# A change to a kernel

A Trainium2 kernel in raw Bass. Each change is traced through the code before it is run; then its result is given, and at the end why.

## The inputs

From the reference program:

~~~python
kernel_name = 'mk_prb_d2_jaxref_r4_139f95'
~~~

The reference program's inputs, by name, type and shape:

~~~text
L0_attn_x: float32 [4, 1024, 256]
L0_attn_W_qkv: float32 [256, 768]
L0_attn_b_qkv: float32 [768]
L0_attn_W_out: float32 [256, 256]
L0_attn_b_out: float32 [256]
L0_ffn_Wq: float32 [256, 256]
L0_ffn_routers: float32 [255, 256]
L0_ffn_leaf_keys: float32 [256, 256]
L0_ffn_leaf_values: float32 [256, 256]
L0_ffn_Wout_w: float32 [256, 256]
L0_ffn_Wout_b: float32 [256]
L1_attn_W_kqv: float32 [256, 768]
L1_attn_b_kqv: float32 [768]
L1_attn_W_o: float32 [256, 256]
L1_attn_b_o: float32 [256]
L1_ffn_router_w: float32 [256, 8]
L1_ffn_gate_w: float32 [8, 256, 256]
L1_ffn_up_w: float32 [8, 256, 256]
L1_ffn_down_w: float32 [8, 256, 256]
L1_ffn_shared_gate_w: float32 [256, 512]
L1_ffn_shared_up_w: float32 [256, 512]
L1_ffn_shared_down_w: float32 [512, 256]
~~~

## The kernel

This version passes the check below. Parts that the changes do not touch are left out, as marked.

~~~python
from contextlib import ExitStack
import concourse.bass as bass
from concourse import mybir
F32 = mybir.dt.float32
BF16 = mybir.dt.bfloat16
F32R = mybir.dt.float32r
ACT = mybir.ActivationFunctionType
ALU = mybir.AluOpType
AX = mybir.AxisListType
P = 128
B, T, D = 4, 1024, 256
N = B * T
NT = N // P
TB = T // P
KD = D // P
H, DK = 16, 16
NODE = 255
DEPTH = 8
E, ES = 8, 2
EA = E + ES
FF = 256
C = 512
NC_ = T // C
EPS = 1e-5
SCALE = 1.0 / DK ** 0.5
NEG = -1.0e30
LOWEST = -3.0e38
HP = 8
G4 = 4
NG = H // G4
PAIRS = [(0, 0), (0, 1), (1, 0), (1, 1), (0, 2), (2, 0)]
ROWS = len(PAIRS) * DK
ROWS_M = ROWS + 3
class Steps:
    def __init__(self, eng, sem):
        self.eng, self.sem, self.at, self.n, self.outer = eng, sem, 0, 0, []
    def did(self, instruction):
        instruction.then_inc(self.sem, 1)
        self.n += 1
        self.eng.wait_ge(self.sem, self.at + self.n)
    def enter(self, i, per):
        self.outer.append((self.at, self.n))
        self.at, self.n = self.at + self.n + i * per, 0
    def leave(self, count, per):
        assert self.n == per, (self.n, per)
        self.at, self.n = self.outer.pop()
        self.n += count * per
def spread(main, other):
    merged, k = [], 0
    for i, item in enumerate(main):
        merged.append(item)
        upto = len(other) * (i + 1) // len(main)
        merged += other[k:upto]
        k = upto
    return merged
steps = [(qc, kt) for qc in range(NC_) for kt in range(4 * (qc + 1))]
units = [(hh, i, part) for half in range(2) for hh in range(G4) for i in range(4 * half, 4 * half + 4)
         for part in range(1 + half)]
NS_, NU = len(steps), len(units)
AT = NU // 8
ALONE = NU // 2
AHEAD = NU // 4
KQ_ORDER = [0, 2, 1, 3]
NV = NC_ * EA
NQ = 2 * NV
def outputs(first, end):
    return [(e, 0, j - lag) for j in range(first, end + 1) for e, lag in (("O1", 0), ("O3", 1), ("O2", 0), ("O4", 1))
            if first <= j - lag < end]
def attention_order():
    def both_halves(kind, g):
        return [(kind, g, 0), (kind, g, 1)]
    first = NU // 3
    order = [("A", 0, u) for u in range(first)] + [("N", 0, 0), ("NT", 0, 0)]
    order += [("A", 0, u) for u in range(first, ALONE)] + [("R", 0, 0)]
    early = outputs(0, TB // 2)
    pending = None
    for g in range(NG):
        todo = [("A", g + 1, u) for u in range(NU)] if 0 < g < NG - 1 else []
        if g == 0:
            todo = [("A", 0, u) for u in range(ALONE, NU)]
        order += [("S0", g, 0), ("S1", g, 0)]
        transpose = []
        for t in range(NS_):
            found, todo = todo[:AT], todo[AT:]
            if found and not todo and found[0][1] > g:
                found += both_halves("N", g + 1)
            turn = g == 0 and t == 3
            more = t + 1 < NS_ and not turn
            order += found[0:2] + [("S0", g, t + 1)] * more + found[2:3] + [("S1", g, t + 1)] * more
            order += found[3:4] + [("PV", g, t)] + found[4:]
            if pending:
                order.append(pending)
                pending = None
            order += transpose
            transpose = both_halves("NT", g + 1) if ("N", g + 1, 1) in found else []
            if g + 1 == NG and t >= 5:
                order += early[:3]
                del early[:3]
            if t + 1 == NS_ or steps[t + 1][0] != steps[t][0]:
                order.append(("CE", g, steps[t][0]))
                pending = ("CT", g, steps[t][0])
            if turn:
                todo = [("A", 1, u) for u in range(NU)]
                order += [("N", 0, 1), *todo[:2], ("NT", 0, 1), *todo[2:6], ("RT", 0, 0), *todo[6:AHEAD],
                          ("S0", 0, 4), ("S1", 0, 4)]
                todo = todo[AHEAD:]
            if g == 0 and t == 0:
                order.append(("STATS", 0, 0))
        order += transpose
    return order + early + [pending] + outputs(TB // 2, TB)
def tile_order():
    order = [(e, 0) for e in ("T0", "T1", "T1L", "T2", "T3")]
    for j in range(TB):
        back, more = j > 0, j + 1 < TB
        for e in ("H0", "H1", "K0", "H2", "T0", "K0L", "H3", "K1", "H4", "K1A", "T1", "H5", "T1L", "H6",
                  "T2", "H7", "H8", "T3", "H9", "H10"):
            if e[0] == "H":
                order.append((e, j))
            elif e[0] == "K" and back:
                order.append((e, j - 1))
            elif e[0] == "T" and more:
                order.append((e, j + 1))
    return order + [(e, TB - 1) for e in ("K0", "K0L", "K1", "K1A")]
def expert_order():
    order = []
    for q in range(NQ + 2):
        for e, lag in (("G", 0), ("X", 1), ("U", 0), ("D", 2), ("M", 0)):
            if 0 <= q - lag < NQ:
                order.append((e, q - lag))
    return order
ATTENTION, TILES, EXPERTS = attention_order(), tile_order(), expert_order()
BOTH = spread(EXPERTS, TILES)
USES = [e for e in TILES if e[0] in ("T1", "T2", "T3", "K0", "K1")]
TILE_USE = {e: n for n, e in enumerate(USES)}
LAST_READ = {"T1": "xlow_ready", "T2": "half_ready", "T3": "tanh_done", "K0": "clow_ready", "K1": "x2_done"}
OWN = [(HP, HP + (H - HP + 1) // 2), (HP + (H - HP + 1) // 2, H)]
SHARE = [(0, 3), (3, 6), (6, HP)]
def a_bank(g, u):
    if g == 0 and u < ALONE:
        return (0, 1, 3, 4, 5, 6)[u % 6], 5
    return u % 2, 1
def output_banks(u):
    if u <= TB // 2:
        return 0, 1, u
    return (0, 3)[u % 2], (1, 4)[u % 2], u - 1
def q_span(qc, kt):
    first = max(qc * C, kt * P)
    return first, (qc + 1) * C - first
def build(nc, x, w_qkv, b_qkv, w_out, b_out0, wq, routersT, leafT, woutT, wout_b, w_kqv, b_kqv, b_kq, w_o,
          b_o, router_w, w_gate, w_up, w_down, out):
    ctx = ExitStack()
    with ctx:
        def sb(name, shape, dt=F32):
            return ctx.enter_context(nc.sbuf_tensor(name, shape, dt))
        xs = sb("xs", [P, NT, D])
        wqkv_r = sb("wqkv_r", [P, 2, KD, 3 * D], F32R)
        rq_r = sb("rq_r", [P, 2, KD, D], F32R)
        wout_r = sb("wout_r", [P, 2, KD, D], F32R)
        lw_r = sb("lw_r", [P, 2, KD, D], F32R)
        wkqv_r = sb("wkqv_r", [P, 2, KD, 3 * D], F32R)
        wo_r = sb("wo_r", [P, 2, KD, D], F32R)
        rw_r = sb("rw_r", [P, 2, KD, E], F32R)
        rw_s = sb("rw_s", [P, KD, E])
        bias_r = sb("bias_r", [2, 6 * D], F32R)
        BQKV, BOUT, BV, BO = 0, 3 * D, 4 * D, 5 * D
        ones_r = sb("ones_r", [2, P], F32R)
        bkq = sb("bkq", [P, 4])
        ident = sb("ident", [P, P])
        identb = sb("identb", [P, P], BF16)
        mask_n = sb("mask_n", [P, P], BF16)
        mask_t = sb("mask_t", [P, P], BF16)
        one = sb("one", [P, 1])
        pause = sb("pause", [P, 1])
        idle = sb("idle", [P, 3])
        half = sb("half", [P, TB])
        st = sb("st", [P, 2 * TB, 6])
        mv = sb("mv", [P, 2 * TB, 2])
        var = sb("var", [P, 2 * TB])
        rstd = sb("rstd", [P, 2 * TB])
        xbT = sb("xbT", [P, 2, KD, T], F32R)
        nmp = sb("nmp", [P, G4, TB, 2])
        nm = sb("nm", [P, TB, G4])
        nmr = sb("nmr", [P, TB, G4])
        nmb = sb("nmb", [P, TB, G4], BF16)
        ns = sb("ns", [P, TB, 3, G4])
        rc = sb("rc", [P, G4, G4])
        LG = sb("LG", [P, TB, E])
        LP = sb("LP", [P, TB, E])
        CMB = sb("CMB", [P, TB, E])
# ... lines 190 to 194 left out
        AREA = 26944
# ... lines 196 to 198 left out
        def take(shape, dt=F32, rows=P):
            words = 1
            for n in shape:
                words *= n
            if dt == BF16:
                words //= 2
            pieces.append(nc.alloc_sbuf_tensor_at(f"piece{len(pieces)}", [rows, *shape], dt, offset=base + 4 * free[0]))
            free[0] += (words + 7) // 8 * 8
            assert free[0] <= AREA, free[0]
            return pieces[-1][(slice(None),) * (1 + len(shape))]
        parts = take([4, 3, T], BF16)
        QS = [take([G4, T], BF16) for _ in range(2)]
        KS = [take([G4, T], BF16) for _ in range(2)]
        rest_at, free[0] = free[0], 0
        QS.append(take([G4, T], BF16))
        KS.append(take([G4, T], BF16))
        assert free[0] <= 4 * 3 * T // 2
        free[0] = 4 * 3 * T // 2 + G4 * T // 2
        cT = [take([2, KD, P], F32R) for _ in range(2)]
        free[0] = rest_at
        pt_at = free[0]
        PT = [take([G4, C]) for _ in range(2)]
        vaug = take([TB, H, 32])
        ctxN = take([TB, D])
        CA = take([C])
        NR = take([T], BF16, rows=3 * G4)
        cT8 = take([T], rows=E)
        free[0] = pt_at
        XF = [take([C]) for _ in range(2)]
        RR = take([C])
# ... lines 229 to 232 left out
        SG = [take([C]) for _ in range(2)]
        HS = [take([C]) for _ in range(2)]
        HF = [take([C]) for _ in range(2)]
        h_at = free[0]
        HR = [take([2, C], F32R) for _ in range(4)]
        tiles_at = free[0]
        free[0] = h_at
        YT = take([KD, NC_, C])
        free[0] = tiles_at
        prod = take([H, H, DK])
        qkv = [take([H, 3, DK]) for _ in range(2)]
        gates = [take([D]) for _ in range(2)]
        xn = [take([D]) for _ in range(2)]
        xnT = [take([2, KD, P], F32R) for _ in range(2)]
        att = take([H, H])
        prob = take([H, H])
        mx = take([H])
        sums = take([H])
        ctx0 = [take([H, DK]) for _ in range(2)]
        tree = [take([2 ** l]) for l in range(1, DEPTH)]
        leaf = [take([D // 2, 2]) for _ in range(2)]
        clT = [take([2, 4, P], F32R) for _ in range(2)]
        free[0] = 0
        wq_s, rT_s, lT_s, wwT_s = (take([KD, D]) for _ in range(4))
        wqkv_s, wkqv_s = (take([KD, 3 * D]) for _ in range(2))
        wout_s, wo_s = (take([KD, D]) for _ in range(2))
        eraw = [take([KD, 3 * FF]) for _ in range(2)]
        ehl = [take([2, KD, 3 * FF], F32R) for _ in range(2)]
        assert free[0] <= tiles_at
        free[0] = tiles_at
        braw = take([7 * D], rows=1)
        blow = take([6 * D], F32R, rows=1)
        plain_ones = take([C], rows=ES)
        PS = ctx.enter_context(nc.psum_tensor("PS", [P, 8, C], F32))
        ACC, TILE = 3, 7
        scr_parts = nc.dram_tensor("scr_parts", (4, P, 3, T), BF16).ap()
        scr_ones = nc.dram_tensor("scr_ones", (3 * G4, T), BF16).ap()
        scr_cmb = nc.dram_tensor("scr_cmb", (EA, T), F32).ap()
        scr_w = nc.dram_tensor("scr_w", (EA, P, 2, KD, 3 * FF), F32).ap()
        s = {name: ctx.enter_context(nc.semaphore(name)) for name in (
            "folds_loaded x_loaded others_loaded wqkv_loaded w_loaded const_done fold_done high_done low_done rest_done brow_loaded "
            "bsum_ready blow_ready bias_ready ones_stored consts_ready eraw0 eraw1 ehigh_done elow0 elow1 e_stored0 e_stored1 "
            "d_step p_step "
            "var_ready rstd_ready xn_ready xT_done xhigh_ready xlow_ready half_ready proj1_done "
            "proj2_done qkv_ready tanh_done gate_ready mulp_done part_reduced shifted probs_ready "
            "leaf_ready ctx_ready backT_done chigh_ready clow_ready out_done x2_done "
            "aug_ready ln_ready lnT_done bhigh_ready blow2_ready kq_done kq_evac parts_ready "
            "parts_stored v_done v_evac lshifted lprobs_ready cmb_ready cmbT_done cmbT_ready "
            "cmb_stored stack0 stack1 stack2 neg0 neg1 neg2 a_scored a_maxed ns_ready nsT_done nr_ready "
            "s_scored p_ready pv_done c_evac ctxT_done cn_done woT_done wohigh_ready wolow_ready "
            "wo_done wo_added "
            "ew0 ew1 ec0 ec1 gu_done silu_done hs_ready hf_ready hhigh_ready hlow_ready y_done "
            "y_evac yT_done y_added stored").split()}
        stack, neg = [s["stack0"], s["stack1"], s["stack2"]], [s["neg0"], s["neg1"], s["neg2"]]
        eraw_loaded = [s["eraw0"], s["eraw1"]]
        elow_done = [s["elow0"], s["elow1"]]
        e_stored = [s["e_stored0"], s["e_stored1"]]
        ew, ec = [s["ew0"], s["ew1"]], [s["ec0"], s["ec1"]]
        def W(eng, name, b, per, c):
            if c > 0:
                eng.wait_ge(s[name] if isinstance(name, str) else name, b * per + c)
        block = ctx.enter_context(nc.Block())
        @block.sync
        def _(sp):
            xv = x.rearrange("(n p) d -> p n d", p=P)
            wv = lambda w: w.rearrange("(k p) n -> p k n", p=P)
            row = lambda a: a.rearrange("(o n) -> o n", o=1)
            sp.dma_start(xs[:, 0:TB, :], xv[:, 0:TB, :]).then_inc(s["x_loaded"], 16)
            for dst, src in ((wq_s, wq), (rT_s, routersT), (lT_s, leafT), (wwT_s, woutT)):
                sp.dma_start(dst, wv(src)).then_inc(s["folds_loaded"], 16)
            sp.wait_ge(s["consts_ready"], 1)
            sp.dma_start(scr_ones, NR).then_inc(s["ones_stored"], 16)
            for c in range(NC_):
                sp.dma_start(scr_cmb[E:EA, c * C:(c + 1) * C], plain_ones).then_inc(s["ones_stored"], 16)
            for o, src in ((0, b_qkv), (3 * D, b_out0), (6 * D, wout_b), (5 * D, b_o)):
                sp.dma_start(braw[:, o:o + src.shape[0]], row(src)).then_inc(s["brow_loaded"], 16)
            sp.dma_start(braw[:, 4 * D:5 * D], row(b_kqv)[:, 2 * D:3 * D]).then_inc(s["brow_loaded"], 16)
            sp.dma_start(wqkv_s, wv(w_qkv)).then_inc(s["wqkv_loaded"], 16)
            for dst, src in ((wout_s, w_out), (wkqv_s, w_kqv), (wo_s, w_o), (rw_s[:, :, :], router_w)):
                sp.dma_start(dst, wv(src)).then_inc(s["w_loaded"], 16)
            sp.dma_start(bkq[:, :], b_kq).then_inc(s["w_loaded"], 16)
            for e in range(EA + 1):
                if e < EA:
                    if e >= 2:
                        sp.wait_ge(elow_done[e % 2], e // 2)
                    for o, w in enumerate((w_gate, w_up, w_down)):
                        sp.dma_start(eraw[e % 2][:, :, o * FF:(o + 1) * FF], wv(w[e])).then_inc(eraw_loaded[e % 2], 16)
                if e == 1:
                    for i in range(1, B):
                        sp.dma_start(xs[:, i * TB:(i + 1) * TB, :], xv[:, i * TB:(i + 1) * TB, :]).then_inc(s["others_loaded"], 16)
                if e >= 1:
                    sp.wait_ge(elow_done[(e - 1) % 2], (e - 1) // 2 + 1)
                    sp.dma_start(scr_w[e - 1], ehl[(e - 1) % 2].bitcast(F32)).then_inc(e_stored[(e - 1) % 2], 16)
            def attention(b):
                def store_parts(n):
                    W(sp, "parts_ready", b, 8, 4 * n + 4)
                    for blk in KQ_ORDER[2 * n:2 * n + 2]:
                        sp.dma_start(scr_parts[blk], parts[:, blk, :, :]).then_inc(s["parts_stored"], 16)
                def load_stack(g):
                    if g % 2 == 0:
                        W(sp, "parts_stored", b, 64, 32 * (g // 2) + 32)
                    W(sp, "pv_done", b, NG * NS_, NS_ * (g - 2))
                    p0 = (g % 2) * G4 * DK
                    for dst, base, side in ((KS, 0, 1), (QS, 2, 0)):
                        for r, pair in enumerate(PAIRS):
                            src = scr_parts[base + g // 2, p0:p0 + G4 * DK, pair[side], :]
                            sp.dma_start(dst[g % 3][r * DK:(r + 1) * DK, :, :],
                                         src.rearrange("(h d) t -> d h t", d=DK)).then_inc(stack[g % 3], 16)
                    if g < 3:
                        sp.dma_start(KS[g][ROWS:ROWS_M, :, :], scr_ones.rearrange("(p h) t -> p h t", h=G4)).then_inc(stack[g], 16)
                def load_neg(g):
                    for c in range(2):
                        W(sp, "nr_ready", b, 2 * NG, 2 * g + c + 1)
                        t = slice(c * C, (c + 1) * C)
                        for p in range(3):
                            sp.dma_start(QS[g % 3][ROWS + p:ROWS + p + 1, :, t], NR[p * G4:(p + 1) * G4, t]).then_inc(neg[g % 3], 16)
                store_parts(0)
                load_stack(0)
                load_stack(1)
                store_parts(1)
                load_neg(0)
                W(sp, "cmbT_ready", b, 2, 2)
                sp.dma_start(scr_cmb[0:E, :], cT8).then_inc(s["cmb_stored"], 16)
                load_stack(2)
                load_neg(1)
                load_stack(3)
                load_neg(2)
                load_neg(3)
            def load_cb(e, slot):
                src = scr_cmb[bass.ds(e, 1), :].partition_broadcast(P).rearrange("p o t -> p (o t)")
                sp.dma_start(cb[slot], src).then_inc(ec[slot], 16)
            def experts(b):
                W(sp, "pv_done", b, NG * NS_, NG * NS_)
                W(sp, "cmb_stored", b, 16, 16)
                for e in range(2):
                    load_cb(e, e)
                for e in range(2, EA):
                    W(sp, "hf_ready", b, NQ, 4 * (e - 1))
                    load_cb(e, e % 2)
                W(sp, "y_added", b, TB, TB)
                ov = out.rearrange("(b n p) d -> b p n d", p=P, b=B)
                sp.dma_start(ov[bass.ds(b, 1), :, :, :].rearrange("o p n d -> p (o n) d"),
                             xs[:, bass.ds(b * TB, TB), :]).then_inc(s["stored"], 16)
            for slot in range(2):
                sp.wait_ge(e_stored[slot], 16 * (EA // 2))
            with sp.Fori(0, B - 1) as b:
                attention(b)
                experts(b)
            attention(B - 1)
            experts(B - 1)
            sp.wait_ge(s["stored"], B * 16)
        @block.gpsimd
        def _(pool):
            G = nc.gpsimd
            step = Steps(pool, s["p_step"])
            step.did(G.memset(ident[:, :], 0.0))
            step.did(G.affine_select(out=ident[:, :], in_=ident[:, :], compare_op=ALU.not_equal, fill=1.0,
                                     base=0, pattern=[[-1, P]], channel_multiplier=1))
            G.memset(NR, 1.0)
            step.did(G.memset(plain_ones, 1.0))
            G.tensor_scalar(ones_r[:, :], plain_ones[:, 0:P], 1.0, None, ALU.mult).then_inc(s["consts_ready"], 1)
# ... lines 394 to 402 left out
            def power(n, sl):
                pool.wait_ge(s["var_ready"], n)
                lo = sl * TB
                G.tensor_tensor(rstd[:, lo:lo + TB], var[:, lo:lo + TB], half[:, :], ALU.pow).then_inc(s["rstd_ready"], 1)
            def tile(kind, j, bt):
# ... lines 408 to 421 left out
                for l in levels:
# ... lines 423 to 428 left out
                    if l == DEPTH - 1:
                        W(pool, "backT_done", bt, TB, j - 1)
                    to = leaf[sl] if l == DEPTH - 1 else tree[l].rearrange("p (n c) -> p n c", c=2)
                    step.did(G.tensor_tensor(to[:, :, 1], tree[l - 1], g[:, m - 1:2 * m - 1], ALU.mult))
                    i = G.tensor_tensor(to[:, :, 0], tree[l - 1], to[:, :, 1], ALU.subtract)
                    if l < DEPTH - 1:
                        step.did(i)
                    else:
                        i.then_inc(s["leaf_ready"], 1)
                if 6 <= h < 6 + len(SHARE):
# ... lines 439 to 446 left out
            def expert(kind, q, b):
# ... lines 448 to 450 left out
                e, c = divmod(v, 2)
                if q % 4 == 2 and 2 <= e + 1 < EA:
                    W(pool, "y_done", b, NQ, 4 * e)
                    rest(2)
                    load_weights(e + 1)
                if v % 2 == 0 and q % 2 == 0:
                    W(pool, ec[e % 2], b, 16 * 5, 16 * (e // 2 + 1))
                W(pool, "hs_ready", b, NQ, q + 1)
                W(pool, "hlow_ready", b, NQ, q - 1)
                G.tensor_tensor(HF[q % 2], HS[q % 2], cb[e % 2][:, c * C:(c + 1) * C], ALU.mult).then_inc(s["hf_ready"], 1)
            def rest(i):
                G.tensor_tensor(idle[:, i:i + 1], one[:, :], one[:, :], ALU.mult)
            def load_weights(e):
                G.dma_start(ww[e % 2], scr_w[e]).then_inc(ew[e % 2], 16)
            def both(b, events):
                for kind, n in events:
                    if kind[0] in "THK":
                        tile(kind, n, b + 1)
                    else:
                        expert(kind, n, b)
            def start(b):
                W(pool, "ln_ready", b, TB, 1)
                rest(0)
                G.memset(vaug[:, :, :, DK:32], 1.0).then_inc(s["aug_ready"], 1)
                W(pool, "pv_done", b, NG * NS_, 3 * NS_)
                rest(1)
                for e in range(2):
                    load_weights(e)
# ... lines 479 to 481 left out
            for kind, j in TILES:
                tile(kind, j, 0)
                if kind == "H9" and j < EA // 2:
                    pool.wait_ge(s["ehigh_done"], 2 * j + 2)
                    G.tensor_tensor(ehl[1][:, 1, :, :], eraw[1], ehl[1][:, 0, :, :].bitcast(F32), ALU.subtract).then_inc(elow_done[1], 1)
# ... lines 487 to 500 left out
        def _(dve):
            V = nc.vector
            step = Steps(dve, s["d_step"])
            def low(to, whole, high):
                return V.tensor_tensor(to, whole, high.bitcast(F32), ALU.subtract)
            def norm_stats(tile0, sl, first=0):
                lo = sl * TB
                V.memset(pause[:, :], 0.0)
                for j in range(first, TB):
                    i = V.bn_stats(st[:, lo + j, :], xs[:, tile0 + j, :])
                step.did(i)
                V.memset(pause[:, :], 0.0)
                for j in range(TB):
                    i = V.bn_aggr(mv[:, lo + j, :], st[:, lo + j, :])
                step.did(i)
                V.tensor_scalar(var[:, lo:lo + TB], mv[:, lo:lo + TB, 1], EPS, None, ALU.add).then_inc(s["var_ready"], 1)
# ... lines 517 to 532 left out
                def scores(a, z):
                    return V.tensor_tensor(prod[:, a:z, :, :], q[:, a:z, :].unsqueeze(2).to_broadcast([P, z - a, H, DK]),
                                           k.unsqueeze(1).to_broadcast([P, z - a, H, DK]), ALU.mult)
                def values(a, z):
                    return V.tensor_tensor(prod[:, a:z, :, :], prob[:, a:z, :].unsqueeze(2).to_broadcast([P, z - a, DK, H]),
                                           v.rearrange("p g d -> p d g").unsqueeze(1).to_broadcast([P, z - a, DK, H]), ALU.mult)
                def summed(a, z):
                    return V.tensor_reduce(att[:, a:z, :], prod[:, a:z, :, :], AX.X, ALU.add)
# ... lines 541 to 588 left out
            def expert(kind, q, b):
                if kind == "M":
                    W(dve, "silu_done", b, NQ, q + 1)
                    W(dve, "gu_done", b, 2 * NQ, 2 * q + 2)
                    W(dve, "hf_ready", b, NQ, q - 1)
                    V.tensor_tensor(HS[q % 2], SG[q % 2], PS[:, (2 * q + 1) % 3, :], ALU.mult).then_inc(s["hs_ready"], 1)
                elif kind == "X":
                    W(dve, "hhigh_ready", b, NQ, q + 1)
                    low(HR[q % 4][:, 1, :], HF[q % 2], HR[q % 4][:, 0, :]).then_inc(s["hlow_ready"], 1)
            def both(b, events):
                for kind, n in events:
                    if kind[0] in "THK":
                        tile(kind, n, b + 1)
                    else:
                        expert(kind, n, b)
                for j in range(TB):
                    W(dve, "yT_done", b, TB, j + 1)
                    V.tensor_tensor(xs[:, b * TB + j, :], PS[:, j % 2, 0:D], xs[:, b * TB + j, :], ALU.add).then_inc(s["y_added"], 1)
            def attention(b, more):
                dve.wait_ge(s["x2_done"], b * TB + TB)
                norm_stats(b * TB, 1, TB - 1)
# ... lines 610 to 626 left out
                for kind, g, u in ATTENTION:
                    if kind == "A":
                        hh, i, part = units[u]
                        w = min(C, (i + 1) * P - part * C)
                        W(dve, "a_scored", b, NG * NU, g * NU + u + 1)
                        V.tensor_reduce(nmp[:, hh, i, part:part + 1], PS[:, a_bank(g, u)[0], 0:w], AX.X, ALU.max).then_inc(s["a_maxed"], 1)
                    elif kind == "N":
                        W(dve, "a_maxed", b, NG * NU, NU // 3 if (g, u) == (0, 0) else (g + 1) * NU)
                        W(dve, "nsT_done", b, 2 * NG, 2 * g - 1 + u)
                        i = slice(4 * u, 4 * u + 4)
                        step.did(V.tensor_reduce(nm[:, i, :].rearrange("p i h -> p h i"), nmp[:, :, i, :], AX.X, ALU.max))
# ... lines 638 to 642 left out
                        V.tensor_copy(ns[:, i, 1, :], nmb[:, i, :])
                        V.tensor_tensor(ns[:, i, 2, :], nmr[:, i, :], nmb[:, i, :], ALU.subtract).then_inc(s["ns_ready"], 1)
                    elif kind == "STATS":
                        if more:
                            norm_stats((b + 1) * TB, 0)
                    elif kind == "R":
# ... lines 649 to 666 left out
                    elif kind == "CT":
                        k = 2 * g + u
                        W(dve, "ctxT_done", b, 2 * NG, k + 1)
                        got = PS[:, 2, :].rearrange("p (q h e) -> p q h e", q=4, h=G4)
                        step.did(V.reciprocal(rc[:, :, :], got[:, :, :, DK]))
                        V.tensor_tensor(ctxN[:, 4 * u:4 * u + 4, g * G4 * DK:(g + 1) * G4 * DK].rearrange("p q (h d) -> p q h d", d=DK),
                                        got[:, :, :, 0:DK], rc[:, :, :].unsqueeze(3).to_broadcast([P, 4, G4, DK]),
                                        ALU.mult).then_inc(s["cn_done"], 1)
                    elif kind == "O2":
# ... lines 676 to 681 left out
            def low_xb(b, j):
                W(dve, "bhigh_ready", b, TB, j + 1)
                t = slice(j * P, (j + 1) * P)
                low(xbT[:, 1, :, t], PS[:, 4 + j % 2, 0:D].rearrange("p (k t) -> p k t", k=KD), xbT[:, 0, :, t]).then_inc(s["blow2_ready"], 1)
            dve.wait_ge(s["rstd_ready"], 1)
            marks = [i for i, e in enumerate(TILES) if e[0] in ("H1", "H8")][:EA]
            for i, (kind, j) in enumerate(TILES):
                tile(kind, j, 0)
                if (kind, j) == ("H4", 0):
# ... lines 691 to 693 left out
                    i_low.then_inc(s["rest_done"], 1)
                if i in marks and marks.index(i) % 2 == 0:
                    e = marks.index(i)
                    dve.wait_ge(s["ehigh_done"], e + 1)
# ... lines 698 to 711 left out
        def _(act):
            A = nc.scalar
# ... lines 714 to 741 left out
            def expert(kind, q, b):
                if kind == "G":
                    W(act, "gu_done", b, 2 * NQ, 2 * q + 1)
                    W(act, "hs_ready", b, NQ, q - 1)
                    A.activation(SG[q % 2], PS[:, (2 * q) % 3, :], ACT.Silu).then_inc(s["silu_done"], 1)
                elif kind == "X":
                    W(act, "hf_ready", b, NQ, q + 1)
                    W(act, "y_done", b, NQ, q - 3)
                    A.copy(HR[q % 4][:, 0, :], HF[q % 2]).then_inc(s["hhigh_ready"], 1)
            def both(b, events):
                for kind, n in events:
                    if kind[0] in "THK":
                        tile(kind, n, b + 1)
                    else:
                        expert(kind, n, b)
                W(act, "y_done", b, NQ, NQ)
                A.copy(YT[:, 0, :, :], PS[:, ACC:ACC + 2, :])
                A.copy(YT[:, 1, :, :], PS[:, ACC + 2:ACC + 4, :]).then_inc(s["y_evac"], 1)
            def attention(b):
                for j in range(TB):
                    W(act, "lnT_done", b, TB, j + 1)
                    A.copy(xbT[:, 0, :, j * P:(j + 1) * P], PS[:, 4 + j % 2, 0:D].rearrange("p (k t) -> p k t", k=KD)).then_inc(s["bhigh_ready"], 1)
                for u in range(8):
                    W(act, "kq_done", b, 8, u + 1)
                    W(act, "parts_ready", b, 8, u - 1)
                    blk = KQ_ORDER[u // 2]
                    c = u % 2
                    A.activation(XF[u % 2], PS[:, u % 4, :], ACT.Identity, bias=bkq[:, blk:blk + 1])
                    A.activation(parts[:, blk, 0, c * C:(c + 1) * C], PS[:, u % 4, :], ACT.Identity,
                                 bias=bkq[:, blk:blk + 1]).then_inc(s["kq_evac"], 1)
                for j in range(TB):
                    W(act, "v_done", b, TB, j + 1)
                    if j == 0:
                        W(act, "aug_ready", b, 1, 1)
                    A.copy(vaug[:, j, :, 0:DK], PS[:, 4 + j % 2, 0:D].rearrange("p (h d) -> p h d", d=DK))
                    A.copy(LG[:, j, :], PS[:, 4 + j % 2, D:D + E]).then_inc(s["v_evac"], 1)
                for kind, g, u in ATTENTION:
                    if kind == "NT":
                        W(act, "nsT_done", b, 2 * NG, 2 * g + u + 1)
                        if u == 0 and g > 0:
                            W(act, neg[g - 1], b, 96 * (1 + (g == 1)), 96)
                        A.copy(NR[:, u * C:(u + 1) * C], PS[0:3 * G4, 2, :]).then_inc(s["nr_ready"], 1)
                    elif kind == "R":
                        W(act, "lshifted", b, 1, 1)
                        A.activation(LP[:, :, :], LP[:, :, :], ACT.Exp).then_inc(s["lprobs_ready"], 1)
                    elif kind == "RT":
                        for c in range(2):
                            W(act, "cmbT_done", b, 2, c + 1)
                            A.copy(cT8[:, c * C:(c + 1) * C], PS[0:E, 2, :]).then_inc(s["cmbT_ready"], 1)
                    elif kind in ("S0", "S1"):
                        w, p = q_span(*steps[u])[1], int(kind[1])
                        if p == 0:
                            W(act, "pv_done", b, NG * NS_, g * NS_ + u - 1)
                        W(act, "s_scored", b, 2 * NG * NS_, 2 * (g * NS_ + u) + p + 1)
                        A.activation(PT[u % 2][:, 2 * p:2 * p + 2, 0:w], PS[:, 3 + 2 * p:5 + 2 * p, 0:w], ACT.Exp,
                                     scale=SCALE).then_inc(s["p_ready"], 1)
                    elif kind == "CE":
                        k = 2 * g + u
                        W(act, "pv_done", b, NG * NS_, g * NS_ + (4 if u == 0 else NS_))
                        W(act, "ctxT_done", b, 2 * NG, k)
                        A.copy(CA, PS[:, 7, :]).then_inc(s["c_evac"], 1)
                    elif kind == "O1":
                        W(act, "woT_done", b, TB, u + 1)
                        W(act, "wo_done", b, TB, u - 1)
                        A.copy(cT[u % 2][:, 0, :, :], PS[:, output_banks(u)[0], 0:D].rearrange("p (k t) -> p k t", k=KD)).then_inc(s["wohigh_ready"], 1)
            act.wait_ge(s["bsum_ready"], 1)
            A.copy(bias_r[0:1, :], braw[:, 0:6 * D]).then_inc(s["high_done"], 1)
            act.wait_ge(s["wqkv_loaded"], 16)
            A.copy(wqkv_r[:, 0, :, :], wqkv_s).then_inc(s["high_done"], 1)
            act.wait_ge(s["fold_done"], 1)
            A.copy(rq_r[:, 0, :, :], PS[:, 0:2, 0:D])
            A.copy(lw_r[:, 0, :, :], PS[:, 2:4, 0:D]).then_inc(s["high_done"], 1)
            marks = [i for i, e in enumerate(TILES) if e[0] in ("H0", "H7")][:EA]
            for i, (kind, j) in enumerate(TILES):
                tile(kind, j, 0)
                if (kind, j) == ("T3", 0):
                    act.wait_ge(s["w_loaded"], 5 * 16)
                    for r, w in ((wout_r, wout_s), (wkqv_r, wkqv_s), (wo_r, wo_s), (rw_r, rw_s[:, :, :])):
                        A.copy(r[:, 0, :, :], w).then_inc(s["high_done"], 1)
                if i in marks:
# ... lines 822 to 834 left out
        def _(pe):
            M = nc.tensor
            def three(to, left, right, start, stop=True, blocks=range(KD)):
                passes = [(k, a, z) for k in blocks for a, z in ((0, 0), (0, 1), (1, 0))]
                for n, (k, a, z) in enumerate(passes):
                    last = M.matmul(to, left(a, k), right(z, k), start=start and n == 0, stop=stop and n + 1 == len(passes))
                return last
            def bias(to, at, n):
                M.matmul(to, ones_r[:, :], bias_r[:, at:at + n], start=True, stop=False)
# ... lines 844 to 854 left out
            def tile(kind, j, bt):
# ... lines 856 to 866 left out
                elif kind in ("T2", "T3"):
                    left = lambda a, k: xnT[sl][:, a, k, :]
                    if kind == "T2":
                        W(pe, "xlow_ready", bt, TB, j + 1)
                        bias(PS[:, TILE, :], BQKV, C)
                        three(PS[:, TILE, :], left, lambda z, k: wqkv_r[:, z, k, 0:C], False).then_inc(s["proj1_done"], 1)
                    else:
                        bias(PS[:, TILE, 0:D], BQKV + C, D)
                        three(PS[:, TILE, 0:D], left, lambda z, k: wqkv_r[:, z, k, C:3 * D], False)
# ... lines 876 to 890 left out
            def expert(kind, q, b):
                v, f = divmod(q, 2)
                e, c = divmod(v, 2)
                if kind in ("G", "U"):
                    n = 2 * q + (kind == "U")
                    if kind == "G" and q == 4 * e:
                        W(pe, ew[e % 2], b, 16 * 5, 16 * (e // 2 + 1))
                    if n >= 3:
                        W(pe, "hs_ready" if (n - 3) % 2 else "silu_done", b, NQ, (n - 3) // 2 + 1)
                    o = (n % 2) * FF + f * P
                    three(PS[:, n % 3, :], lambda a, k: ww[e % 2][:, a, k, o:o + P], lambda z, k: xbT[:, z, k, c * C:(c + 1) * C],
                          True).then_inc(s["gu_done"], 1)
                elif kind == "D":
                    W(pe, "hlow_ready", b, NQ, q + 1)
                    for m in range(KD):
                        last = three(PS[:, ACC + 2 * m + c, :], lambda a, k: ww[e % 2][:, a, k, 2 * FF + m * P:2 * FF + (m + 1) * P],
                                     lambda z, k: HR[q % 4][:, z, :], e == 0 and f == 0, stop=e == EA - 1 and f == 1, blocks=[f])
                    last.then_inc(s["y_done"], 1)
            def both(b, events):
                for kind, n in events:
                    if kind[0] in "THK":
                        tile(kind, n, b + 1)
                    else:
                        expert(kind, n, b)
                W(pe, "y_evac", b, 1, 1)
                for j in range(TB):
                    W(pe, "y_added", b, TB, j - 1)
                    for m in range(KD):
                        last = M.transpose(PS[:, j % 2, m * P:(m + 1) * P], YT[:, m, j // 4, (j % 4) * P:(j % 4 + 1) * P], ident[:, :])
                    last.then_inc(s["yT_done"], 1)
            def attention(b):
# ... lines 922 to 942 left out
                for kind, g, u in ATTENTION:
                    Q, K = QS[g % 3], KS[g % 3]
                    if kind == "A":
                        hh, i, part = units[u]
                        w = min(C, (i + 1) * P - part * C)
                        if u == 0:
                            n = 16 * 2 * len(PAIRS)
                            W(pe, stack[g % 3], b, n + 16 + n * (g % 3 == 0), n + 16 + n * (g == 3))
                        if g == 0 and u == 0:
                            W(pe, "v_evac", b, TB, TB)
                        bank, later = a_bank(g, u)
                        W(pe, "a_maxed", b, NG * NU, g * NU + u - later)
                        diag = (i + 1) * P - part * C <= C
                        last = M.matmul(PS[:, bank, 0:w], Q[0:ROWS, hh, i * P:(i + 1) * P], K[0:ROWS, hh, part * C:part * C + w],
                                        start=True, stop=not diag)
                        if diag:
                            last = M.matmul(PS[:, bank, w - P:w], identb[:, :], mask_n[:, :], start=False, stop=True)
                        last.then_inc(s["a_scored"], 1)
                    elif kind == "NT":
                        W(pe, "ns_ready", b, 2 * NG, 2 * g + u + 1)
                        W(pe, "cn_done", b, 2 * NG, 2 * (g - 1) + 1)
                        if u == 1:
                            W(pe, "nr_ready", b, 2 * NG, 2 * g + 1)
                        for j in range(4):
                            last = M.transpose(PS[0:3 * G4, 2, j * P:(j + 1) * P], ns[:, 4 * u + j, :, :].rearrange("p a h -> p (a h)"), ident[:, :])
                        last.then_inc(s["nsT_done"], 1)
                    elif kind == "RT":
                        W(pe, "cmb_ready", b, 1, 1)
                        W(pe, "nr_ready", b, 2 * NG, 2)
                        for c in range(2):
                            W(pe, "cmbT_ready", b, 2, c)
                            for j in range(4):
                                last = M.transpose(PS[0:E, 2, j * P:(j + 1) * P], CMB[:, 4 * c + j, :], ident[:, :])
                            last.then_inc(s["cmbT_done"], 1)
                    elif kind in ("S0", "S1"):
                        qc, kt = steps[u]
                        q0, w = q_span(qc, kt)
                        p = int(kind[1])
                        if u == 0 and p == 0:
                            W(pe, neg[g % 3], b, 96 * (1 + (g % 3 == 0)), 48 if g == 0 else 96 * (g // 3 + 1))
                            if g == 0:
                                W(pe, "a_maxed", b, NG * NU, ALONE)
                        elif g == 0 and u == 4 and p == 0:
                            W(pe, neg[0], b, 2 * 96, 96)
                        W(pe, "p_ready", b, 2 * NG * NS_, 2 * (g * NS_ + u) + p - 1)
                        for hh in (2 * p, 2 * p + 1):
                            diag = q0 == kt * P
                            last = M.matmul(PS[:, 3 + hh, 0:w], K[0:ROWS_M, hh, kt * P:(kt + 1) * P], Q[0:ROWS_M, hh, q0:q0 + w],
                                            start=True, stop=not diag)
                            if diag:
                                last = M.matmul(PS[:, 3 + hh, 0:P], identb[:, :], mask_t[:, :], start=False, stop=True)
                        last.then_inc(s["s_scored"], 1)
                    elif kind == "PV":
                        qc, kt = steps[u]
                        q0, w = q_span(qc, kt)
                        W(pe, "p_ready", b, 2 * NG * NS_, 2 * (g * NS_ + u) + 2)
                        if kt == 0:
                            W(pe, "c_evac", b, 2 * NG, 2 * g + qc)
                            if g == 0:
                                W(pe, "v_evac", b, TB, TB)
                        for hh in range(G4):
                            last = M.matmul(PS[32 * hh:32 * hh + 32, 7, q0 - qc * C:q0 - qc * C + w], vaug[:, kt, g * G4 + hh, :],
                                            PT[u % 2][:, hh, 0:w], start=kt == 0, stop=kt == 4 * qc + 3)
                        last.then_inc(s["pv_done"], 1)
                    elif kind == "CT":
                        k = 2 * g + u
                        W(pe, "c_evac", b, 2 * NG, k + 1)
                        W(pe, "cn_done", b, 2 * NG, k)
                        W(pe, "nr_ready", b, 2 * NG, 2 * min(NG, g + 1 + u))
                        W(pe, "cmbT_ready", b, 2, 2)
                        for j in range(4):
                            last = M.transpose(PS[:, 2, j * P:(j + 1) * P], CA[:, j * P:(j + 1) * P], ident[:, :])
                        last.then_inc(s["ctxT_done"], 1)
                    elif kind == "O1":
                        W(pe, "cn_done", b, 2 * NG, 2 * (NG - 1) + 1 + u // 4)
                        W(pe, "wolow_ready", b, TB, output_banks(u)[2])
                        for k in range(KD):
                            last = M.transpose(PS[:, output_banks(u)[0], k * P:(k + 1) * P], ctxN[:, u, k * P:(k + 1) * P], ident[:, :])
                        last.then_inc(s["woT_done"], 1)
                    elif kind == "O3":
                        W(pe, "wolow_ready", b, TB, u + 1)
                        W(pe, "wo_added", b, TB, output_banks(u)[2])
                        to = PS[:, output_banks(u)[1], 0:D]
# ... lines 1026 to 1037 left out
def kernel(**inputs):
# ... lines 1039 to 1058 left out
    aps = [nc.dram_tensor(f"in_{k}", v.shape, mybir.dt.from_np(v.dtype), kind="ExternalInput").ap() for k, v in laid.items()]
    out = nc.dram_tensor("out_0", (N, D), F32, kind="ExternalOutput").ap()
# ... lines 1061 to 1064 left out
~~~

## The check

Each version is built for the chip and then run in the instruction-level simulator with its race detector on. The run must end, and the outputs must be finite and agree with the reference within bounds. A version can fail by a data race, a semaphore race, a deadlock, NaN or inf, wrong values, a read of memory that it has not written, or a refusal by the build. The simulator fills memory that was never written with NaN and refuses most reads of bytes that still belong to an earlier tile.

## Change 1, to the kernel above

~~~diff
--- before.py
+++ after.py
@@ -58,8 +58,6 @@
          for part in range(1 + half)]
 NS_, NU = len(steps), len(units)
 AT = NU // 8
-ALONE = NU // 2
-AHEAD = NU // 4
 KQ_ORDER = [0, 2, 1, 3]
 NV = NC_ * EA
 NQ = 2 * NV
@@ -71,21 +69,18 @@
         return [(kind, g, 0), (kind, g, 1)]
     first = NU // 3
     order = [("A", 0, u) for u in range(first)] + [("N", 0, 0), ("NT", 0, 0)]
-    order += [("A", 0, u) for u in range(first, ALONE)] + [("R", 0, 0)]
+    order += [("A", 0, u) for u in range(first, NU)] + [("N", 0, 1), ("NT", 0, 1), ("R", 0, 0)]
     early = outputs(0, TB // 2)
     pending = None
     for g in range(NG):
-        todo = [("A", g + 1, u) for u in range(NU)] if 0 < g < NG - 1 else []
-        if g == 0:
-            todo = [("A", 0, u) for u in range(ALONE, NU)]
+        todo = [("A", g + 1, u) for u in range(NU)] if g + 1 < NG else []
         order += [("S0", g, 0), ("S1", g, 0)]
         transpose = []
         for t in range(NS_):
             found, todo = todo[:AT], todo[AT:]
-            if found and not todo and found[0][1] > g:
+            if found and not todo:
                 found += both_halves("N", g + 1)
-            turn = g == 0 and t == 3
-            more = t + 1 < NS_ and not turn
+            more = t + 1 < NS_
             order += found[0:2] + [("S0", g, t + 1)] * more + found[2:3] + [("S1", g, t + 1)] * more
             order += found[3:4] + [("PV", g, t)] + found[4:]
             if pending:
@@ -99,11 +94,8 @@
             if t + 1 == NS_ or steps[t + 1][0] != steps[t][0]:
                 order.append(("CE", g, steps[t][0]))
                 pending = ("CT", g, steps[t][0])
-            if turn:
-                todo = [("A", 1, u) for u in range(NU)]
-                order += [("N", 0, 1), *todo[:2], ("NT", 0, 1), *todo[2:6], ("RT", 0, 0), *todo[6:AHEAD],
-                          ("S0", 0, 4), ("S1", 0, 4)]
-                todo = todo[AHEAD:]
+            if g == 0 and t == 2:
+                order.append(("RT", 0, 0))
             if g == 0 and t == 0:
                 order.append(("STATS", 0, 0))
         order += transpose
@@ -136,7 +128,7 @@
 OWN = [(HP, HP + (H - HP + 1) // 2), (HP + (H - HP + 1) // 2, H)]
 SHARE = [(0, 3), (3, 6), (6, HP)]
 def a_bank(g, u):
-    if g == 0 and u < ALONE:
+    if g == 0:
         return (0, 1, 3, 4, 5, 6)[u % 6], 5
     return u % 2, 1
 def output_banks(u):
@@ -278,7 +270,7 @@
             "leaf_ready ctx_ready backT_done chigh_ready clow_ready out_done x2_done "
             "aug_ready ln_ready lnT_done bhigh_ready blow2_ready kq_done kq_evac parts_ready "
             "parts_stored v_done v_evac lshifted lprobs_ready cmb_ready cmbT_done cmbT_ready "
-            "cmb_stored stack0 stack1 stack2 neg0 neg1 neg2 a_scored a_maxed ns_ready nsT_done nr_ready "
+            "cmb_stored stack0 stack1 stack2 neg_early neg0 neg1 neg2 a_scored a_maxed ns_ready nsT_done nr_ready "
             "s_scored p_ready pv_done c_evac ctxT_done cn_done woT_done wohigh_ready wolow_ready "
             "wo_done wo_added "
             "ew0 ew1 ec0 ec1 gu_done silu_done hs_ready hf_ready hhigh_ready hlow_ready y_done "
@@ -344,8 +336,9 @@
                     for c in range(2):
                         W(sp, "nr_ready", b, 2 * NG, 2 * g + c + 1)
                         t = slice(c * C, (c + 1) * C)
+                        loaded = s["neg_early"] if (g, c) == (0, 0) else neg[g % 3]
                         for p in range(3):
-                            sp.dma_start(QS[g % 3][ROWS + p:ROWS + p + 1, :, t], NR[p * G4:(p + 1) * G4, t]).then_inc(neg[g % 3], 16)
+                            sp.dma_start(QS[g % 3][ROWS + p:ROWS + p + 1, :, t], NR[p * G4:(p + 1) * G4, t]).then_inc(loaded, 16)
                 store_parts(0)
                 load_stack(0)
                 load_stack(1)
@@ -779,7 +772,11 @@
                     if kind == "NT":
                         W(act, "nsT_done", b, 2 * NG, 2 * g + u + 1)
                         if u == 0 and g > 0:
-                            W(act, neg[g - 1], b, 96 * (1 + (g == 1)), 96)
+                            if g == 1:
+                                W(act, "neg_early", b, 48, 48)
+                                W(act, neg[0], b, 144, 48)
+                            else:
+                                W(act, neg[g - 1], b, 96, 96)
                         A.copy(NR[:, u * C:(u + 1) * C], PS[0:3 * G4, 2, :]).then_inc(s["nr_ready"], 1)
                     elif kind == "R":
                         W(act, "lshifted", b, 1, 1)
@@ -979,11 +976,13 @@
                         q0, w = q_span(qc, kt)
                         p = int(kind[1])
                         if u == 0 and p == 0:
-                            W(pe, neg[g % 3], b, 96 * (1 + (g % 3 == 0)), 48 if g == 0 else 96 * (g // 3 + 1))
                             if g == 0:
-                                W(pe, "a_maxed", b, NG * NU, ALONE)
+                                W(pe, "neg_early", b, 48, 48)
+                                W(pe, "a_maxed", b, NG * NU, NU)
+                            else:
+                                W(pe, neg[g % 3], b, 144 if g == 3 else 96, 144 if g == 3 else 96)
                         elif g == 0 and u == 4 and p == 0:
-                            W(pe, neg[0], b, 2 * 96, 96)
+                            W(pe, neg[0], b, 144, 48)
                         W(pe, "p_ready", b, 2 * NG * NS_, 2 * (g * NS_ + u) + p - 1)
                         for hh in (2 * p, 2 * p + 1):
                             diag = q0 == kt * P
~~~

### Trace

1. Hunks in order:
 - `ALONE`, `AHEAD` go.
 - `attention_order`: all of A(0), then N/NT(0,1) and R, now precede the first S; A(1) spreads over group 0; the `turn` block goes; RT follows t=2.
 - `a_bank`: six banks for all of group 0.
 - Semaphore `neg_early` is added.
 - `load_neg`: (g,c)=(0,0) signals `neg_early`.
 - ACT NT and PE S waits follow the new counts.

2. Sizes. `units`: 4·4·1 + 4·4·2 = 48 = NU. `steps`: 4 + 8 = 12 = NS_. AT = 6, NU//3 = 16. The order is A(0,0..15), N(0,0), NT(0,0), A(0,16..47), N(0,1), NT(0,1), R, S0/S1(0,0). In group 0 each t takes six A(1), so t=7 takes A(1,42..47) and appends N(1,0), N(1,1); NT(1,*) comes at the end of t=8. Groups 1 and 2 keep that shape and group 3 has no A. Every event still occurs once, so event-driven counts, including `Steps` totals, keep their per-batch values.

3. PSUM banks of A(0). Units cycle through banks 0,1,3,4,5,6, with PE wait `g * NU + u - later`, later=5. A(0,6) reuses bank 0 and waits a_maxed ≥ 1: unit 0 is read. A(0,24) waits 19: unit 18, the previous user, is read. A(0,47) in bank 6 waits 42: unit 41 is read. Bank 2 stays out of the cycle. Does S0(0,0), writing banks 3 and 4, collide with the last maxima? The new line `W(pe, "a_maxed", b, NG * NU, NU)` demands all 48. A(1,0), bank 0, asks only 48+0-1 = 47, but it follows S0(0,0) on the PE queue, whose wait was already 48. A(1,1) in bank 1 waits 48. No overlap remains between readers and writers here.

4. Bank 2. NT(0,1) has `W(pe, "nr_ready", ..., 2 * g + 1)` = 1, so half 0 is evacuated. RT waits nr_ready 2, then cmbT_ready 1 for its second half. CT(0,0), emitted in t=4, waits nr_ready 2·min(4,1) = 2 and cmbT_ready 2; RT at t=2 lies before it on PE and ACT. NT(1,0) at t=8 waits cn_done 1, from DVE's CT(0,0). CT(0,1), emitted at g=1 t=0, waits nr_ready 4, and NT(1,1) is already past on PE. So each reuse of the bank has a count behind it.

5. Half maxima. N(0,1) waits a_maxed 48 on DVE; its nsT_done count is 2·0-1+1 = 0, so it does not wait, and it writes `ns[:, i]` for i 4..7, untouched by NT(0,0). N(1,0) waits nsT_done 1 and N(1,1) waits 2, matching the halves of `ns`. `nmp`: A(1,0) follows N(0,1) in DVE order, and that reduce sits in `step.did`, which waits for it. Formerly A(1) also followed N(0,1), so nothing is newly exposed.

6. New semaphore counts. Per batch, `neg_early` receives 3·16 = 48; neg[0] receives 48 (g=0, c=1) + 96 (g=3) = 144; neg[1] and neg[2] receive 96. PE: S(0,0) waits 48b+48 on `neg_early`; S(0,4) waits 144b+48; S(1,0) and S(2,0) wait 96b+96; S(3,0) waits 144b+144. Last batch, b=3: S(3,0) waits 576 = 4·144. ACT: NT(1,0) waits `neg_early` 48 and neg[0] 144b+48; NT(2,0) and NT(3,0) wait 96 on neg[1], neg[2]. All agree.

7. Can different DMAs meet one of these waits? The Trainium skill's DMA page warns that two DMAs in flight on one semaphore can fill an intermediate count. With NT(0,1) now ahead of S(0,0), c=0 and c=1 can be in flight together, and a count of 48 on a shared semaphore would have been ambiguous. The split answers it: each of 48 and 144b+48 is the full total issued so far. Could g=3 increments reach neg[0] before the 144b+48 waits? `load_neg(3)` waits nr_ready 7, produced by ACT NT(3,0), after ACT's own NT(1,0) wait and after PE's NT(3,0), itself later than S0(0,4). The next batch's `neg_early` increments need that batch's NT, equally later than both waits. Ordered.

8. Bytes behind the waits. S(0,0..3) has qc=0 and reads Q columns from kt·128 to 512, that is c=0. S(0,4) is the first with qc=1, columns 512..1023, and waits for c=1. Rows 96..98 are written while A(0) or A(1) may run; A reads `Q[0:ROWS]`, 96 rows, so it never touches them. NR half 1 is overwritten by NT(1,1) after NT(1,0) waited for both halves' loads. Rows of KS are ones from `load_stack`, counted in stack.

9. Deadlock hunt. SP: `load_neg(0)` asks nr_ready 1 and 2, both before any S; then cmbT_ready 2. PE reaches RT after S(0,0..3) and PV(0,0..2), needing only neg_early, v_evac and p_ready. A(1,0) at t=0 needs stack[1], loaded before `load_neg(0)`. SP then runs `load_stack(2)` (parts_stored 64), `load_neg(1)` (nr_ready 4, group 0 t=8), `load_stack(3)` (pv_done 12), `load_neg(2)`. A(2) at g=1 needs stack[2], already issued; A(3) at g=2 needs `load_stack(3)`, which waits only for group 0. ACT R follows NT(0,1), which needs DVE N(0,1), which precedes R on DVE: no circle. DVE's A(1) maxima follow R, and R needs lprobs_ready, which ACT gives before S0(0,0).

10. S0(0,4) now precedes PV(0,3). ACT S0 at u=4 waits pv_done 4-1 = 3, so PT[0]'s last reader PV(0,2) is done; PE's PV(0,3) waits p_ready 8, from S1(0,3). CE(0,0) waits pv_done 4; PV(0,4), first into bank 7 again, waits c_evac 1. ACT meets S0/S1(0,4) first, then CE, and PE's S(0,4), PV(0,3) come in a compatible order.

11. cT8 is written a little earlier, at t=2. Its reader DMA of the preceding batch is waited on through cmb_stored in `experts`. `load_stack(2)` over `parts` still waits parts_stored 64.

12. Left-out lines of R, N, `attention` and `tile` might name `ALONE` or neg; that cannot be seen. One extra semaphore leaves the list of roughly 125 names under the 256 on the core that the skill's overview gives, of which some are reserved.

13. Forecast: no fault follows from the printed lines. The riskiest new access is S(0,0..3) reading the c=0 rows while c=1 may be loading; `W(pe, "neg_early", b, 48, 48)` closes it, with `W(pe, neg[0], b, 144, 48)` for the other half. Remaining doubt lies in unseen lines. A pass is expected.

Verdict before the run: it passes the check (chance of passing: 88 in 100).

### Result

The version passed the check.

## Why change 1 passed

A near version failed with a semaphore race:

~~~text
SemaphoreRace: SP (I-267) increments semaphore 168:neg0 from 48 to 64 and is not ordered after PE (I-8427)'s wait for it >= 48, which can be met by SP (I-261) (incremented it to 16), SP (I-262) (incremented it to 32), SP (I-263) (incremented it to 48) and also by SP (I-262) (incremented it to 32), SP (I-263) (incremented it to 48) and this update: on hardware the wait may pass after either.
~~~

From that version to this one:

~~~diff
--- before.py
+++ after.py
@@ -271,5 +271,5 @@
             "aug_ready ln_ready lnT_done bhigh_ready blow2_ready kq_done kq_evac parts_ready "
             "parts_stored v_done v_evac lshifted lprobs_ready cmb_ready cmbT_done cmbT_ready "
-            "cmb_stored stack0 stack1 stack2 neg0 neg1 neg2 a_scored a_maxed ns_ready nsT_done nr_ready "
+            "cmb_stored stack0 stack1 stack2 neg_early neg0 neg1 neg2 a_scored a_maxed ns_ready nsT_done nr_ready "
             "s_scored p_ready pv_done c_evac ctxT_done cn_done woT_done wohigh_ready wolow_ready "
             "wo_done wo_added "
@@ -337,6 +337,7 @@
                         W(sp, "nr_ready", b, 2 * NG, 2 * g + c + 1)
                         t = slice(c * C, (c + 1) * C)
+                        loaded = s["neg_early"] if (g, c) == (0, 0) else neg[g % 3]
                         for p in range(3):
-                            sp.dma_start(QS[g % 3][ROWS + p:ROWS + p + 1, :, t], NR[p * G4:(p + 1) * G4, t]).then_inc(neg[g % 3], 16)
+                            sp.dma_start(QS[g % 3][ROWS + p:ROWS + p + 1, :, t], NR[p * G4:(p + 1) * G4, t]).then_inc(loaded, 16)
                 store_parts(0)
                 load_stack(0)
@@ -772,5 +773,9 @@
                         W(act, "nsT_done", b, 2 * NG, 2 * g + u + 1)
                         if u == 0 and g > 0:
-                            W(act, neg[g - 1], b, 96 * (1 + (g == 1)), 96)
+                            if g == 1:
+                                W(act, "neg_early", b, 48, 48)
+                                W(act, neg[0], b, 144, 48)
+                            else:
+                                W(act, neg[g - 1], b, 96, 96)
                         A.copy(NR[:, u * C:(u + 1) * C], PS[0:3 * G4, 2, :]).then_inc(s["nr_ready"], 1)
                     elif kind == "R":
@@ -972,9 +977,11 @@
                         p = int(kind[1])
                         if u == 0 and p == 0:
-                            W(pe, neg[g % 3], b, 96 * (1 + (g % 3 == 0)), 48 if g == 0 else 96 * (g // 3 + 1))
                             if g == 0:
+                                W(pe, "neg_early", b, 48, 48)
                                 W(pe, "a_maxed", b, NG * NU, NU)
+                            else:
+                                W(pe, neg[g % 3], b, 144 if g == 3 else 96, 144 if g == 3 else 96)
                         elif g == 0 and u == 4 and p == 0:
-                            W(pe, neg[0], b, 2 * 96, 96)
+                            W(pe, neg[0], b, 144, 48)
                         W(pe, "p_ready", b, 2 * NG * NS_, 2 * (g * NS_ + u) + p - 1)
                         for hh in (2 * p, 2 * p + 1):
~~~

The change is easiest to break at the first score step. `S0(0,0)` may start once the c=0 rows of `QS[0]` have landed, while the c=1 loads are already allowed: N(0,1) and NT(0,1) now stand before the first S, so `nr_ready` can reach 2 before PE waits.

In the near version all six loads signalled `neg[0]`, and PE waited for 48 of them. Its message shows that wait (PE I-8427, neg0 >= 48) met either by I-261, I-262, I-263, or by I-262, I-263 and I-267. I-267 is likely the first c=1 load. The count 48 therefore does not say which three loads have landed. The Trainium skill's DMA page gives the same rule: DMAs in flight on one semaphore can fill an intermediate count.

`loaded = s["neg_early"] if (g, c) == (0, 0) else neg[g % 3]` separates them. `neg_early` gets 3·16 = 48 per batch, and PE waits for 48b+48. `neg[0]` gets 48 from c=1 and 96 from group 3, and `W(pe, neg[0], b, 144, 48)` waits for the whole of what can have been issued by then.

In the starting kernel N(0,1) and NT(0,1) came after S(0,0..3), so PE's wait of 48 preceded the c=1 loads.

The trace in hindsight. The forecast was right. Step 7 decided it: it named the ambiguous 48 and the split that ends it, and showed that group 3's loads come after both `144b+48` waits. Step 6's totals recount as 48, 144, 96 and 96, and 4·144 = 576 in the last batch.

Step 9 is false in "needing only neg_early, v_evac and p_ready": before RT, PE also waits for `a_maxed` 48 at S0(0,0), and for `stack[1]` and further `a_maxed` counts at A(1,0..17). DVE gives those counts without needing RT, so the conclusion stands.

Step 12's "roughly 125 names" is too high: the printed list has 102 names, 103 with `neg_early`, which is still under the 256 on the core, of which some are reserved. The step also rested on left-out lines, and its doubt about `ALONE` or neg named there is settled by the pass in the simulator. Running on a chip: not run.

To carry over. When a reordering lets two batches of DMA loads on one semaphore be in flight together, check that each wait's count is the full total that can have been issued by then; otherwise order the later batch's increments after the wait or after the increments it counts, or give the batches separate semaphores.
